# A change to a kernel

A Trainium2 kernel in raw Bass. Each change is traced through the code before it is run; then its result is given, and at the end why.

## The inputs

From the reference program:

~~~python
kernel_name = 'mk_xattn_ffn_d1_seqx_r4_10a197'
~~~

The reference program's inputs, by name, type and shape:

~~~text
x: float32 [16, 112, 256]
ctx_1024: float32 [16, 375, 256]
L0_xattn_w_sim: float32 [768]
L0_xattn_b_sim: float32 [1]
L0_xattn_W_qv: float32 [1024, 256]
L0_xattn_b_qv: float32 [256]
L0_ffn_ln1_w: float32 [4, 256]
L0_ffn_ln2_w: float32 [4, 256]
L0_ffn_wq: float32 [4, 256, 1024]
L0_ffn_wk: float32 [4, 256, 256]
L0_ffn_wv: float32 [4, 256, 256]
L0_ffn_wo: float32 [4, 1024, 256]
L0_ffn_wr: float32 [4, 256, 8]
L0_ffn_wg: float32 [4, 8, 256, 512]
L0_ffn_wu: float32 [4, 8, 256, 512]
L0_ffn_wd: float32 [4, 8, 512, 256]
~~~

## The kernel

This version passes the check below. Parts that the changes do not touch are left out, as marked.

~~~python
from contextlib import ExitStack
import concourse.bass as bass
from concourse import mybir
ALU = mybir.AluOpType
ACT = mybir.ActivationFunctionType
AX_X = mybir.AxisListType.X
F32 = mybir.dt.float32
BF16 = mybir.dt.bfloat16
U32 = mybir.dt.uint32
I32 = mybir.dt.int32
B, S, D = 16, 112, 256
CTX = 375
CR = 125
CB = CTX // CR
L, NH, NKV, HD = 4, 16, 4, 64
FF, E, TOPK = 512, 8, 2
KD = D // 128
GB = 4
GN = GB * S
# ... lines 20 to 26 left out
PARTS = ((0, 9), (9, 16))
PN = max(z - a for a, z in PARTS)
WHOLE = -(-(PARTS[0][1] * S * TOPK - E * (SLOT - 1)) // SLOT)
NT = B * S * TOPK // SLOT + E - 1
# ... lines 31 to 42 left out
C_ID, C_H = 0, 128
# ... lines 44 to 79 left out
        for part, n in ((0, 64), (1, S - 64)):
            row = 64 * part + np.arange(n)[:, None]
            c[64 * j:64 * j + n, C_ROWS + part * S:C_ROWS + part * S + S] = t[None, :] == row
            c[64 * j:64 * j + n, C_CAUSAL + part * S:C_CAUSAL + part * S + S] = np.where(t[None, :] < row, np.float32(NEG), np.float32(0))
    c[:, C_H:C_H + PN] = -0.5
    return c
class Steps:
    def __init__(self, engine, sem, base):
        self.engine, self.sem, self.base, self.n = engine, sem, base, 0
    def __call__(self, instruction):
        self.n += 1
        instruction.then_inc(self.sem, 1)
        self.engine.wait_ge(self.sem, self.base + self.n)
def xattn_ffn(nc, x, ctx_1024, w_sim, b_sim, W_qv, b_qv, ln1_w, ln2_w, wq, wk, wv, wo, wr, wg, wu, wd, const, out):
    with ExitStack() as stack:
        def sb(name, shape, dt=F32):
            return stack.enter_context(nc.sbuf_tensor(name, shape, dt))
        def sem(name):
            return stack.enter_context(nc.semaphore(name))
# ... lines 99 to 104 stand in the diff
        wd_s = arena[:, 16384:24576]
        at = [0]
        def part(width, p=128):
            at[0] += width
            assert at[0] <= 24576
            return arena[0:p, at[0] - width:at[0]]
        dec = [part(CB * D, CR).rearrange("p (c d) -> p c d", c=CB) for _ in range(DECS)]
        decT = part(KD * CTX).rearrange("p (k j) -> p k j", k=KD)
        enc = part(B * D, S).rearrange("p (b d) -> p b d", b=B)
        encT = part(8 * KD * S).rearrange("p (b k i) -> p b k i", b=8, k=KD)
        hqT = part(4 * KD * S).rearrange("p (b k i) -> p b k i", b=4, k=KD)
        ehT = part(4 * KD * S).rearrange("p (b k i) -> p b k i", b=4, k=KD)
        e3T = part(KD * S).rearrange("p (k i) -> p k i", k=KD)
        attn = [part(CTX + 1, S) for _ in range(2)]
        attnT = part(CB * S, CR).rearrange("p (c i) -> p c i", c=CB)
        wqv = part(8 * D).rearrange("p (c n) -> p c n", c=8)
        wmix = part(2 * KD * D).rearrange("p (u k n) -> p u k n", u=2, k=KD)
        res = part(B * D, S).rearrange("p (b d) -> p b d", b=B)
        bqv, w1row, scratch = (part(D, S) for _ in range(3))
# ... lines 124 to 132 left out
        wv_s = sb("wv_s", [128, KD, NKV * HD])
        wo_s = sb("wo_s", [128, 8, D])
        x_sb = sb("x_sb", [S, B, DX])
        y_in = sb("y_in", [S, 2, TOPK, D])
        xnT = sb("xnT", [128, 2, KD, TN])
        QKW = KD * (NH + NKV) * HD
        qk = sb("qk", [128, QKW + 10 * TN])
        q_flat = [qk[:, c * QKW:c * QKW + 8 * TN] for c in range(2)]
        qT = [q.rearrange("p (n t) -> p n t", n=8) for q in q_flat]
        k_flat = [qk[:, c * QKW + 8 * TN:c * QKW + 10 * TN] for c in range(2)]
        keys = [k.rearrange("p (x t) -> p x t", x=2) for k in k_flat]
        raw = qk[:, 0:KD * (NH + NKV) * HD].rearrange("p (k n) -> p k n", k=KD)
        xe = [sb(f"xe{u}", [128, DX])[:, :] for u in range(2)]
        res_l = qk[0:S, 0:B * D].rearrange("p (b d) -> p b d", b=B)
        v_s = sb("v_s", [S, GB, NKV * HD])
        parena = sb("parena", [128, NH * S])
        prob = parena[0:S, :].rearrange("q (n k) -> q n k", n=NH)
        tarena = sb("tarena", [128, NKV * GN])
        probT = tarena[0:S, :].rearrange("k (n t) -> k n t", n=NKV)
# ... lines 152 to 161 stand in the diff
        cst = sb("cst", [128, C_END])
        ident = cst[:, C_ID:C_ID + 128]
        rows_b = sb("rows_b", [128, 2, S], BF16)
        causal_b = sb("causal_b", [128, 2, S], BF16)
        low_b = sb("low_b", [S, S], BF16)
        ones_b = sb("ones_b", [S, S], BF16)
        ln1T = sb("ln1T", [128, L + 1, KD])
        ln2T = sb("ln2T", [128, L, KD])
        wr_s = sb("wr_s", [128, L, KD, E])
        wsT = sb("wsT", [128, 3, KD])
        bsim = sb("bsim", [S, 1])
        lg = sb("lg", [S, 2, E])
        top = sb("top", [S, B, 8])
        idx = sb("idx", [S, B, 8], U32)
        at[0] = 0
        route = sb("route", [S, (4 * PN * TOPK + 1) * E + PN * TOPK])
        def route_part(width):
            at[0] += width
            return route[:, at[0] - width:at[0]]
# ... lines 181 to 187 left out
        whole, over, first, jump = (sb(n, [S, E]) for n in ("whole", "over", "first", "jump"))
# ... lines 189 to 193 left out
        tef = sb("tef", [1, NK - WHOLE, 2 * E])
        tes = sb("tes", [1, NK - WHOLE])
        tew = sb("tew", [1, NK - WHOLE])
        tile_e = sb("tile_e", [1, NT], I32)
        rmax = sb("rmax", [S, NH])
        nmax = sb("nmax", [S, 2, NH])
        rsum = sb("rsum", [S, 2, NH])
        rrec = sb("rrec", [S, NH])
        gate = sb("gate", [S, 2, PN])
        er = sb("er", [128, 2, 2])
        g_tmp = sb("g_tmp", [S, GB + PN])
        ms1, r1 = sb("ms1", [S, GB]), sb("r1", [S, GB])
        ms2, r2 = sb("ms2", [S, B]), sb("r2", [S, PN])
        xsq = sb("xsq", [S, 2, D], BF16)
        ps = stack.enter_context(nc.psum_tensor("ps", [128, 8, 512], F32))
        ld_const, ld_const2, ld_xw, ld_ln = sem("ld_const"), sem("ld_const2"), sem("ld_xw"), sem("ld_ln")
        ld_dec = [sem(f"ld_dec{i}") for i in range(DECS)]
        ld_x = [sem(f"ld_x{i}") for i in range(4)]
        ld_wq = sem("ld_wq")
# ... lines 213 to 218 stand in the diff
        scattered = [sem(f"scattered{i}") for i in range(2)]
        c_bf, z_ready = sem("c_bf"), sem("z_ready")
        enc_ready, xT_done, decT_ready, encT_ready, e3_ready = (sem(n) for n in ("enc_ready", "xT_done", "decT_ready", "encT_ready", "e3_ready"))
        sim_done, max_ready, exp_done, rec_ready, attn_ready, aT_done, aT_ready, hq_done, hq_ready = (sem(n) for n in (
            "sim_done", "max_ready", "exp_done", "rec_ready", "attn_ready", "aT_done", "aT_ready", "hq_done", "hq_ready"))
        bt_top, bt_exp, bt_row, bt_col, hc_ready, wm_ready = (sem(n) for n in (
            "bt_top", "bt_exp", "bt_row", "bt_col", "hc_ready", "wm_ready"))
        eh_ready, xb_ready, p_done, r_ready, x_ready = (sem(n) for n in ("eh_ready", "xb_ready", "p_done", "r_ready", "x_ready"))
        p_v, p_qk, p_sc, p_pt, p_ot, p_wo, p_t2, p_lg, p_t1, p_rt = (sem(n) for n in (
            "p_v", "p_qk", "p_sc", "p_pt", "p_ot", "p_wo", "p_t2", "p_lg", "p_t1", "p_rt"))
        a_v, a_exp, a_pt, a_ot, a_sq1, a_xn1, a_t1, a_sq2, a_t2, a_rt = (sem(n) for n in (
            "a_v", "a_exp", "a_pt", "a_ot", "a_sq1", "a_xn1", "a_t1", "a_sq2", "a_t2", "a_rt"))
        d_rope, d_max, d_norm, d_wo, d_lg, d_x, d_yr, d_oh, d_rt, d_pos, d_te, d_out, d_gate = (sem(n) for n in (
# ... lines 232 to 238 stand in the diff
        ZP = 112
        zero = tarena[0:ZP, 0:5 * DX].rearrange("p (r d) -> p r d", r=5)
        rows = ZP * 5
        ZERO_STORES = HROWS // rows
        assert HROWS % rows == 0
        block = stack.enter_context(nc.Block())
        def bc(ap, axis, shape):
            return ap.unsqueeze(axis).to_broadcast(shape)
        def alone(engine):
            engine.sem_inc(passed, 1)
        def score_bank(b, p):
            return 2 * p if b else 2 - 2 * p
        def heads(b, p):
            n = score_bank(b, p)
            return ps[0:S, n:n + 2, 0:GN].rearrange("q n (h k) -> q n h k", k=S)
        @block.sync
        def _(sp):
            sp.dma_start(cst[:, 0:C_HEAD], const[:, 0:C_HEAD]).then_inc(ld_const, 16)
            def load_x(n):
# ... lines 258 to 281 left out
            def layer_of(a, l):
                return a[l] if isinstance(l, int) else a[bass.ds(l, 1)].rearrange("a r c -> (a r) c")
# ... lines 284 to 292 left out
            def expert_weights(l):
                for e in range(E):
                    sp.wait_ge(p_wo, l * B + e + 1)
                    for w, s, k in ((wg, wg_s, KD), (wu, wu_s, KD), (wd, wd_s, 4)):
                        src = w[l] if isinstance(l, int) else w[bass.ds(l, 1)].rearrange("a e r c -> (a e) r c")
# ... lines 298 to 310 left out
                load_dec(b)
            sp.wait_ge(st_zero, ZERO_STORES * 16)
            for u in range(2):
                sp.dma_start(sorted_y[u:u + 1, :], zero[u:u + 1, 0, 0:D]).then_inc(st_ye[u], 16)
            sp.wait_ge(r_ready, B)
            sp.dma_start(res_d, res).then_inc(st_res, 16)
            sp.wait_ge(x_ready, B)
            def layer_io(l, last):
                sp.wait_ge(st_res, 16)
                sp.wait_ge(moe_done, l + 1)
                expert_weights(l)
                if not last:
                    sp.wait_ge(p_sc, l * 32 + 4 * (NP - 2) + 4)
                    raw_weights(l + 1)
                def load_tile(T, u, peeled=False):
                    if not peeled:
                        sp.wait_ge(m_r, l * NT + T - 1)
                        alone(sp)
                    sp.dma_start(xe[u], sorted_x[bass.ds((NT - 1) * SLOT - T * SLOT, SLOT), :]).then_inc(ld_xe[u], 16)
# ... lines 330 to 335 stand in the diff
                    sp.dma_start(out[gs].rearrange("b s d -> s b d"), x_sb[:, gs, 0:D]).then_inc(st_out, 16)
                def between(piece):
                    if piece == 0:
                        sp.wait_ge(p_wo, (l + 1) * B)
                    if last:
                        gs = slice(GB * piece, GB * piece + GB)
                        sp.dma_start(res_l[:, gs, :], res_d[:, gs, :]).then_inc(ld_res, 16)
                    else:
                        out_weights(l + 1, piece)
                sp.wait_ge(scattered[0], (l + 1) * 16 * PARTS[0][1] * TOPK)
                load_tile(0, 0, True)
                load_tile(1, 1, True)
                if not last:
                    sp.wait_ge(p_v, l * NP + NP)
                    value_weights(l + 1)
                def pair(i, first=False, pieces=False):
                    for u in range(2):
# ... lines 353 to 360 stand in the diff
                    pair(i)
                sp.wait_ge(scattered[1], (l + 1) * 16 * (B - PARTS[0][1]) * TOPK)
                alone(sp)
# ... lines 364 to 370 stand in the diff
                if last:
                    for g in range(1, len(OUT_PIECES)):
                        store_rows(g)
            for l in range(L):
                layer_io(l, l == L - 1)
            sp.wait_ge(st_out, 16 * len(OUT_PIECES))
        @block.gpsimd
        def _(pool):
            pool.memset(tarena[:, :], 0.0).then_inc(z_ready, 1)
            for h in range(2):
                pool.memset(oh_b[h][:, :, :], 0.0).then_inc(z_ready, 1)
            pool.memset(x_sb[:, :, D:DX], 0.0).then_inc(z_ready, 1)
            pool.wait_ge(z_ready, 4)
            ZERO_FROM = B - ZERO_STORES
            assert ZERO_FROM >= 0
            eps = Steps(pool, g_eps, 0)
            def norm_factors(out, var, at=0):
                width = var.shape[-1]
                alone(pool)
# ... lines 390 to 405 left out
            def arrange_weights(n):
                pool.wait_ge(ld_raw, n * 16 * 2)
                alone(pool)
# ... lines 409 to 419 left out
            def gather(l, b):
                if b >= 2:
                    pool.wait_ge(d_yr, l * B + b - 1)
                alone(pool)
                for k in range(TOPK):
                    pool.indirect_dma_start(
                        out=y_in[:, b % 2, k, :], out_offset=None,
                        in_=sorted_y[0:FIRST * SLOT, :] if b < PARTS[0][1] else sorted_y,
                        in_offset=bass.IndirectOffsetOnAxis(ap=pos[:, b, k:k + 1], axis=0)).then_inc(gathered[b % 2], 16)
# ... lines 429 to 462 left out
            def scatter(h, b):
                for k in range(TOPK):
                    pool.indirect_dma_start(
                        out=sorted_x if h == 0 else sorted_x[0:HROWS - WHOLE * SLOT, :],
                        out_offset=bass.IndirectOffsetOnAxis(ap=pos_x[:, b, k:k + 1], axis=0),
                        in_=x_sb[:, b, :], in_offset=None).then_inc(scattered[h], 16)
            def scatter_first(l, a, z):
                if a == 0:
                    pool.wait_ge(d_pos, l * 2 + 1)
                    alone(pool)
                for b in range(a, z):
                    scatter(0, b)
            def move_rows(l):
# ... lines 476 to 478 left out
                alone(pool)
# ... lines 480 to 492 left out
            for i in range(-4, B + 4):
# ... lines 494 to 509 left out
                if ZERO_FROM <= i < B:
                    n = i - ZERO_FROM
                    pool.dma_start(sorted_x[rows * n:rows * n + rows, :].rearrange("(r p) d -> p r d", p=ZP), zero).then_inc(st_zero, 16)
# ... lines 513 to 525 left out
            for b in range(PARTS[0][1], B):
                i = b - PARTS[0][1]
                for k in range(TOPK):
                    pool.indirect_dma_start(
                        out=y_late[i][:, k, :], out_offset=None, in_=sorted_y,
                        in_offset=bass.IndirectOffsetOnAxis(ap=pos[:, b, k:k + 1], axis=0)).then_inc(late[i], 16)
        @block.tensor
        def _(pe):
            pe.wait_ge(ld_const, 16)
            def turn(b):
                pe.wait_ge(ld_dec[b % DECS], (b // DECS + 1) * 16)
                for k in range(KD):
                    for c in range(CB):
                        last = pe.transpose(ps[:, k, c * CR:c * CR + CR],
                                            dec[b % DECS][:, c, :].rearrange("p (m k) -> p k m", k=KD)[:, k], ident[0:CR, 0:CR])
                    last.then_inc(xT_done, 1)
                pe.wait_ge(enc_ready, b + 1)
                for k in range(KD):
                    last = pe.transpose(ps[:, 2, k * S:k * S + S],
                                        enc[:, b, :].rearrange("p (m k) -> p k m", k=KD)[:, k], ident[0:S, 0:S])
# ... lines 546 to 554 left out
            def batt_rows(m):
                pe.wait_ge(max_ready, 4 * m + 4)
                return pe.transpose(ps[0:2, 4, BT_ROW:BT_ROW + S], simmax[:, 2 * m:2 * m + 2], ident[0:S, 0:S])
            def batt_columns(m):
# ... lines 559 to 561 left out
                return pe.transpose(ps[0:S, 4, BT_COL:BT_COL + 2], batt_row, ident[0:2, 0:2])
# ... lines 563 to 570 left out
            def turn_attn(b):
                pe.wait_ge(attn_ready, b + 1)
                for c in range(CB):
                    last = pe.transpose(ps[0:CR, 4, c * S:c * S + S], attn[b % 2][:, c * CR:c * CR + CR], ident[0:S, 0:S])
# ... lines 575 to 601 left out
            def norm_turn(l, g, k, bank, at):
                if k == 0:
                    pe.wait_ge(a_xn1, l * B + 2 * g + 2)
                for u in range(2):
                    last = pe.transpose(ps[:, bank, at + u * S:at + u * S + S],
                                        xn1[:, u, :].rearrange("p (m k) -> p k m", k=KD)[:, k], ident[0:S, 0:S])
# ... lines 608 to 639 left out
            def layer(l, last_layer):
                def turn_probs(b, unit):
# ... lines 642 to 646 left out
                    for i in range(4):
                        last = pe.transpose(ps[0:S, 4 + j, i * S:i * S + S], prob[:, p * 8 + j * 4 + i, :], ident[0:S, 0:S])
# ... lines 649 to 660 left out
                def turn_x(b):
                    pe.wait_ge(d_wo, l * B + b + 1)
                    for k in range(KD):
                        last = pe.transpose(ps[:, 7, k * S:k * S + S],
                                            x_sb[:, b, 0:D].rearrange("p (m k) -> p k m", k=KD)[:, k], ident[0:S, 0:S])
# ... lines 666 to 672 left out
                def out_project(b, p):
                    pe.wait_ge(a_ot, l * 32 + 2 * b + p + 1)
                    for i in range(4):
                        last = pe.matmul(ps[0:S, 6, 0:D], oT[:, p, i * S:i * S + S], wo_s[:, 4 * p + i, :],
# ... lines 677 to 681 left out
                    N = (PARTS[h][1] - PARTS[h][0]) * TOPK
                    out_w = (N + 1) * E
                    hot = oh_b[h][:, :, :].rearrange("p a e -> p (a e)")
                    pe.matmul(ps[0:S, bank, RANKS:RANKS + out_w], ones_b[:, :], hot[:, 0:out_w], start=True, stop=False)
                    for n in range(2, N + 1):
                        pe.matmul(ps[0:S, bank, RANKS + n * E:RANKS + out_w], ones_b[:, :], hot[:, E:E + out_w - n * E],
                                  start=False, stop=False)
                    pe.matmul(ps[0:S, bank, RANKS:RANKS + out_w], low_b[:, :], hot[:, E:E + out_w], start=False, stop=True).then_inc(p_rt, 1)
                wr_l = wr_s[:, bass.ds(l, 1), :, :].rearrange("p a k e -> p (a k) e")
                def turn_tile(T, u, n, bank=5):
                    pe.wait_ge(ld_xe[u], l * 16 * TILES[u] + n * 16)
                    if not (isinstance(T, int) and T < 2):
                        pe.wait_ge(m_xT, l * NT + T)
                    for k in range(KD):
                        last = pe.transpose(ps[:, bank, k * SLOT:k * SLOT + SLOT],
                                            xe[u][:, 0:D].rearrange("p (m k) -> p k m", k=KD)[:, k], ident)
                    last.then_inc(m_tx, 1)
                def up(T, u, e, w, bank, done):
                    for k in range(KD):
# ... lines 701 to 720 stand in the diff
                    return pe.value_load(tile_e[0:1, bass.ds(T, 1)], min_val=0, max_val=E - 1)
                def early_turns(T):
                    n = l + 1
                    if T == AHEAD + 3:
                        pe.wait_ge(d_rt, l * 2 + 2)
                        for k in range(KD):
                            norm_turn(n, 0, k, 7, k * TN)
                    if T == AHEAD + 7:
                        norm_turn(n, 1, 0, 5, 256)
                    if T == AHEAD + 8:
                        pe.wait_ge(a_t1, n * B + 3)
                        norm_turn(n, 1, 1, 5, 256)
                def early_heads(T):
                    n, m = l + 1, T - AHEAD - 3
                    if m == 0:
                        pe.wait_ge(aw_ready, n + 1)
                        pe.wait_ge(a_t1, n * B + 2)
                    if 0 < m < LOADS:
                        pe.wait_ge(d_rope, n * 40 + m)
                    if 0 <= m < LOADS:
                        heads_of(n, 0, m, 7)
                def iteration(b):
                    g, odd = b // 2, b % 2
                    more = g + 1 < NP
                    if b:
# ... lines 746 to 763 left out
                        if b == B - 1:
                            pe.wait_ge(ld_mw, (l + 1) * 16 * 3 * E)
                            pe.wait_ge(d_te, l * 2 + 1)
                            e0, e1 = expert_of(0), expert_of(1)
# ... lines 768 to 801 left out
                        if odd:
                            up(1, 1, e1, wg_s, 2, m_g)
                        else:
                            for T in range(2):
                                turn_tile(T, T, 1, 1 + T)
                    if b == RANK_STEP:
                        count_rows(0, 3)
                    if b == 0:
                        pe.wait_ge(moe_done, l + 1)
                    if not odd:
                        pe.wait_ge(a_v, l * NP + g + 1)
                    if odd and g + 2 < NP:
                        pe.wait_ge(a_pt, l * 64 + b * 4 + 3)
                        for k in range(KD):
                            norm_turn(l, g + 2, k, 4, k * TN)
                    weigh(b)
                def tile(T, u, n, first=False, early=False, end=False, count=False):
                    e = expert_of(T)
                    if not first:
# ... lines 821 to 827 stand in the diff
                    if early:
                        early_turns(T)
                    up(T, u, e, wu_s, 2 * u + 1, m_u)
                    if first:
                        turn_x(B - 1)
                    if not end:
                        turn_tile(T + 1, 1 - u, n)
# ... lines 835 to 850 stand in the diff
                tile(2, 0, 2, count=True)
                tile(3, 1, 3)
                for i in range(2, WHOLE // 2):
                    pair(i)
                pe.wait_ge(d_te, l * 2 + 2)
                alone(pe)
                with pe.Fori(WHOLE // 2, AHEAD // 2) as i:
# ... lines 858 to 867 stand in the diff
                if i >= 3:
                    project(i - 3, 0)
                if i >= 0:
                    if i % 2 == 0:
                        if i:
                            contexts(i // 2 - 1)
                        batt_rows(i // 2)
                    else:
                        batt_columns(i // 2)
                    turn_attn(i)
                if i + 2 < B:
                    turn(i + 2)
                if i >= 3:
                    project(i - 3, 1)
                if i == HEAD_STEP - 1:
                    for k in range(KD):
                        norm_turn(0, 0, k, 7, k * TN)
                if i == HEAD_STEP:
                    pe.wait_ge(aw_ready, 1)
# ... lines 887 to 911 left out
        def _(act):
# ... lines 913 to 952 left out
            def square_in(l, b, first=False):
                if first:
# ... lines 955 to 966 left out
            def copy_in(l, g, k, bank, at, turned=2):
                act.wait_ge(p_t1, l * B + 2 * g + turned)
                if not isinstance(l, int):
                    alone(act)
                scale = ln1T[:, l, k:k + 1] if isinstance(l, int) else ln1T[:, bass.ds(l, 1), k]
# ... lines 972 to 984 left out
            def layer(l, last_layer):
# ... lines 986 to 988 left out
                def copy_outputs(b, p):
                    act.wait_ge(p_ot, l * 32 + 2 * b + p + 1)
                    act.activation(oT[:, p, :], ps[:, 6 + p, 0:GN], ACT.Copy).then_inc(a_ot, 1)
# ... lines 992 to 997 left out
                def copy_out(b):
                    act.wait_ge(p_t2, l * B + b + 1)
                    alone(act)
                    for k in range(KD):
                        last = act.activation(x2T[:, k, :], ps[:, 7, k * S:k * S + S], ACT.Copy,
                                              scale=ln2T[:, bass.ds(l, 1), k])
                    last.then_inc(a_t2, 1)
                def gate_exponents(h):
                    act.wait_ge(d_gate, l * 2 + h + 1)
                    n = PARTS[h][1] - PARTS[h][0]
                    act.activation(gate[:, 1, 0:n], gate[:, 0, 0:n], ACT.Exp).then_inc(a_rt, 1)
                def copy_tile(T, u, bank=5):
                    act.wait_ge(m_tx, l * NT + T + 1)
                    alone(act)
                    for k in range(KD):
                        last = act.activation(xeT[u][:, k, :], ps[:, bank, k * SLOT:k * SLOT + SLOT], ACT.Copy,
                                              scale=ln2T[:, bass.ds(l, 1), k])
                    last.then_inc(m_xT, 1)
                def tanh(T, u):
                    act.wait_ge(m_g, l * NT + T + 1)
                    act.wait_ge(m_r, l * NT + T + 1)
# ... lines 1019 to 1028 stand in the diff
                    if b:
                        copy_outputs(b - 1, 0)
                        copy_outputs(b - 1, 1)
                    if not odd and 0 < g < NP - 1:
                        for k in range(KD):
                            copy_in(l, g + 1, k, 4, k * TN)
                    if b + LEAD - 1 < B:
                        square_in(l, b + LEAD - 1)
                    if b:
                        exponents(l, b, 0)
                        exponents(l, b, 1)
                    else:
                        for u in range(2):
                            act.wait_ge(st_ye[u], l * 16 * TILES[u] + 16)
                    if not odd:
                        copy_values(l, g, 0 if b else 7)
                    copy_probs(b, 0)
                    copy_probs(b, 1)
                    if b:
# ... lines 1048 to 1067 left out
                            for k in range(KD):
                                copy_in(n, 0, k, 7, k * TN)
                    else:
                        if at == 1:
                            square_in(n, 0)
                        if at == 2:
                            norm_in(n, 0)
                        if at == 3:
                            square_in(n, 2)
                        if at == 4:
                            square_in(n, 3)
                        if at == 5:
                            norm_in(n, 1)
                        if at == 7:
                            copy_in(n, 1, 0, 5, 256, 1)
                        if at == 8:
                            copy_in(n, 1, 1, 5, 256)
                def tile(T, u, first=False, ahead=False, end=False):
                    tanh(T, u)
# ... lines 1087 to 1094 stand in the diff
                        copy_tile(T + 1, 1 - u)
                    if ahead:
                        early(T, 1)
                for b in range(B):
# ... lines 1099 to 1105 stand in the diff
                gate_exponents(1)
                with act.Fori(2, AHEAD // 2) as i:
                    tile(i * 2, 0)
                    tile(i * 2 + 1, 1)
                for T in range(AHEAD, NT):
# ... lines 1111 to 1117 stand in the diff
            act.dma_start(dec[0], ctx_1024[0].rearrange("(c p) d -> p c d", p=CR)).then_inc(ld_dec[0], 16)
            for i in range(-4, B):
                if i >= 1:
                    copy_hq(i - 1)
                if i >= 1 and i % 2:
                    batt_exponents(i // 2)
                if 0 <= i + 3 < B:
                    normalise(i + 3, 0)
                if 3 <= i < B - 1:
                    exponents_x(i + 1)
                if i >= 0:
                    copy_attn(i)
                    if i % 2:
                        copy_batt(i // 2)
                    elif i:
                        copy_contexts(i // 2 - 1)
                if 0 <= i + 2 < B:
                    copy_turned(i + 2)
                if -1 <= i < 3:
# ... lines 1137 to 1171 left out
        def _(dve):
            step = Steps(dve, dx, 0)
            def spread_of(src, b, out):
                if b:
                    dve.wait_ge(var_ready[out], b)
                alone(dve)
                step(dve.bn_stats(stats[out], src))
                alone(dve)
# ... lines 1180 to 1233 left out
            def combine(step, l, b):
                rows = [y_in[:, b % 2, k, :] for k in range(TOPK)]
                if l == L and b >= PARTS[0][1]:
                    dve.wait_ge(late[b - PARTS[0][1]], 16 * TOPK)
                    rows = [y_late[b - PARTS[0][1]][:, k, :] for k in range(TOPK)]
# ... lines 1239 to 1241 left out
                step(dve.scalar_tensor_tensor(out=row, in0=rows[0], scalar=wts[:, b, 0:1], in1=row, op0=ALU.mult, op1=ALU.add))
                dve.scalar_tensor_tensor(out=row, in0=rows[1], scalar=wts[:, b, 1:2], in1=row,
# ... lines 1244 to 1248 left out
            def rotate(step, l, g, m, bank, between=None):
# ... lines 1250 to 1253 left out
                if m == 0 and not (isinstance(l, int) and l == 0 and g == 0):
# ... lines 1255 to 1259 left out
                alone(dve)
                dve.stream_shuffle(rope[m % 2][:, :], ps[:, bank, 0:GN], [(i + 16) % 32 for i in range(32)]).then_inc(step.sem, 1)
                step.n += 1
                dve.tensor_tensor(tokens(out_c), tokens(ps[:, bank, 0:GN]), bc(cst[:, C_COS:C_COS + S], 1, [128, GB, S]), ALU.mult)
                dve.wait_ge(step.sem, step.base + step.n)
                ins = dve.tensor_tensor(tokens(rope[m % 2][:, :]), tokens(rope[m % 2][:, :]),
                                        bc(cst[:, C_SIN:C_SIN + S], 1, [128, GB, S]), ALU.mult)
                if m == 0:
                    if between and g > 1:
                        ins.then_inc(step.sem, 1)
                        step.n += 1
                        between(2 * g - 3)
                        dve.wait_ge(step.sem, step.base + step.n)
# ... lines 1273 to 1281 left out
            def layer(l, last_layer):
# ... lines 1283 to 1296 left out
                def top_two(b):
                    dve.wait_ge(d_lg, l * B + b + 1)
                    alone(dve)
                    step(dve.max(top[:, b, :], lg[:, b % 2, :]))
                    alone(dve)
# ... lines 1302 to 1336 left out
                def starts_of_first():
# ... lines 1338 to 1347 left out
                    step(dve.scalar_tensor_tensor(out=first[:, :], in0=ends[:, 0, :], scalar=float(SLOT), in1=whole[:, :],
                                                  op0=ALU.mult, op1=ALU.subtract))
                    step(dve.tensor_tensor(jump[:, :], cst[0:S, C_G:C_G + E], whole[:, :], ALU.subtract))
                    step(dve.tensor_tensor(jump[:, :], jump[:, :], first[:, :], ALU.subtract))
                def place_first(part):
# ... lines 1353 to 1362 left out
                    step(dve.tensor_tensor(rank, rank, spread(first[:, :], N), ALU.add))
# ... lines 1364 to 1449 left out
                    if odd and g + 1 < NP:
                        rotate(step, l, g + 1, 4, 2)
                    if b:
                        top_two(b - 1)
                    if l == 0 and b == 0:
                        dve.wait_ge(x_ready, B)
                        dve.sem_inc(d_x, B - LEAD)
                        dve.sem_inc(d_yr, B - LEAD)
                    if b == RANK_STEP:
                        copy_ranks(0, 3)
                        tiles_of_first()
                    if b == RANK_STEP + 1:
                        place_first(0)
                def copy_factors(T, u):
                    dve.wait_ge(m_tx, l * NT + T + 1)
                    dve.tensor_copy(er[:, u, :], xe[u][:, D + 1:D + 3]).then_inc(m_r, 1)
                def hidden(T, u):
                    inner = Steps(dve, dm, l * NT + T)
# ... lines 1468 to 1475 stand in the diff
                    dve.tensor_copy(ye[u], ps[:, 6, u * D:u * D + D]).then_inc(m_y, 1)
                def finish(b):
                    combine(step, L, b)
                    step(dve.tensor_scalar(x_sb[:, b, 0:D], x_sb[:, b, 0:D], CLIP, -CLIP, ALU.min, ALU.max))
                    if b % GB == 0:
                        dve.wait_ge(ld_res, 16 * (b // GB + 1))
                    dve.tensor_tensor(x_sb[:, b, 0:D], x_sb[:, b, 0:D], res_l[:, b, :], ALU.add).then_inc(d_out, 1)
                def early(T):
                    n, at = l + 1, T - AHEAD
                    if 3 <= at < 3 + LOADS:
                        rotate(step, n, 0, at - 3, 7)
                    if at < LEAD:
# ... lines 1488 to 1493 stand in the diff
                        top_two(B - 1)
                        choose(1)
# ... lines 1496 to 1502 stand in the diff
                copy_factors(0, 0)
# ... lines 1504 to 1509 stand in the diff
                place_second()
                tile(3, 1, 2)
                tile(4, 0, 2)
                experts_of_later()
                tile(5, 1, 3)
                gates(1)
                alone(dve)
                with dve.Fori(3, AHEAD // 2) as i:
                    pair(i)
                for T in range(AHEAD, NT - 1):
                    tile(T, T % 2, T // 2 + T % 2)
                    if last_layer and T > AHEAD:
                        finish(T - AHEAD - 1)
                    if not last_layer:
                        early(T)
# ... lines 1525 to 1530 stand in the diff
                copy_result(NT - 1, 0, NT // 2 + 1)
                if last_layer:
                    for b in range(NT - 2 - AHEAD, B):
                        finish(b)
                else:
                    dve.wait_ge(m_y, (l + 1) * NT)
                    dve.sem_inc(moe_done, 1)
                    assert step.n == (DVE_LAYER if l else DVE_FIRST), step.n
            def startup():
                dve.wait_ge(ld_const2, 16)
                dve.wait_ge(z_ready, 4)
                dve.tensor_copy(tile_e[:, WHOLE:WHOLE + E], cst[0:1, C_E:C_E + E])
            turns = Steps(dve, dv, 0)
            for i in range(-4, B):
                if i >= 1 and i % 2:
                    scale_batt(i // 2)
                if 0 <= i + 1 < B:
                    row_max(i + 1)
# ... lines 1549 to 1572 left out
            mix_weights(B - 3)
            dve.wait_ge(x_ready, LEAD)
            dve.sem_inc(d_x, LEAD)
            dve.sem_inc(d_yr, LEAD)
            add_rows(B - 3)
            mix_weights(B - 2)
            maxima(turns, 0, 0, 0)
            mix_weights(B - 1)
            add_rows(B - 2)
            maxima(turns, 0, 0, 1)
            add_rows(B - 1)
            dve.sem_inc(moe_done, 1)
            assert turns.n == DVE_LEAD
            for l in range(L):
                layer(l, l == L - 1)
RANKS = 256
OUT_PIECES = ((0, 4), (4, 8), (8, 12), (12, 14), (14, 15), (15, 16))
BT_ROW, BT_COL, BT_HC = 3 * S, 4 * S, 4 * S + 2
X_PIECES = ((0, 1), (1, 4), (4, 8), (8, B))
# ... lines 1592 to 1597 stand in the diff
        "L0_ffn_wd"]
def kernel(**inputs):
    import numpy as _np
    import concourse.bacc as _bacc
    from concourse import mybir as _mybir
    from concourse.bass_utils import run_bass_kernel_spmd as _run
    nc = _bacc.Bacc("TRN2", target_bir_lowering=False, num_devices=1)
    arrays, args = {}, []
    given = {name: _np.ascontiguousarray(inputs[name]) for name in _INS}
    given["constants"] = constants()
    for name, a in given.items():
        arrays[f"in_{name}_dram"] = a
        args.append(nc.dram_tensor(f"in_{name}_dram", a.shape, _mybir.dt.from_np(a.dtype), kind="ExternalInput").ap())
    args.append(nc.dram_tensor("out_0_dram", (B, S, D), _mybir.dt.float32, kind="ExternalOutput").ap())
    xattn_ffn(nc, *args)
    r = _run(nc, [arrays], core_ids=[0])
    return r.results[0]["out_0_dram"]
~~~

## The check

Each version is built for the chip and then run in the instruction-level simulator with its race detector on. The run must end, and the outputs must be finite and agree with the reference within bounds. A version can fail by a data race, a semaphore race, a deadlock, NaN or inf, wrong values, a read of memory that it has not written, or a refusal by the build. The simulator fills memory that was never written with NaN and refuses most reads of bytes that still belong to an earlier tile. The race detector takes semaphore waits and drains, with what follows from them, as order. Queue order serves between TensorE's matmuls and transposes, except in the row-tile case below; on another engine it does not order a compute instruction's write after an earlier compute instruction's read, whatever the distance. It also counts as data races, when nothing orders them, two engines on one PSUM bank and 32-partition quadrant, reads included; two matmuls from different row tiles of one tiling mode into one bank and quadrant; and two Pool instructions in which different Q7 cores both read or both write the same 16 partitions, the cores being counted from each operand's start partition. A wait on an engine's compute instruction covers its earlier compute instructions. Most reads of SBUF or PSUM bytes last written under another tensor's name are refused, padding included.

## Change 1, to the kernel above

~~~diff
--- before.py
+++ after.py
@@ -99,6 +99,7 @@
         sorted_x = nc.dram_tensor("sorted_x", [HROWS, DX], F32, kind="Internal").ap()
         sorted_y = nc.dram_tensor("sorted_y", [HROWS, D], F32, kind="Internal").ap()
         res_d = nc.dram_tensor("res_d", [S, B, D], F32, kind="Internal").ap()
+        hid_d = [nc.dram_tensor(f"hid_d{u}", [128, FF], F32, kind="Internal").ap() for u in range(2)]
         arena = sb("arena", [128, 3 * E * KD * FF])
         wg_s = arena[:, 0:8192]
         wu_s = arena[:, 8192:16384]
@@ -152,10 +153,12 @@
         y_late = [arena[0:S, i * TOPK * D:(i + 1) * TOPK * D].rearrange("p (k d) -> p k d", k=TOPK) for i in range(B - PARTS[0][1])]
         xeT = [sb(f"xeT{u}", [128, KD, SLOT]) for u in range(2)]
         th = parena[:, 1024:1536]
-        hid = [parena[:, 512:1024], tarena[:, 0:512]]
-        hidT = tarena[:, 512:1024].rearrange("p (c t) -> p c t", c=4)
+        hid = parena[:, 512:1024]
+        hidB = tarena[:, 0:512]
         ye = [tarena[:, 1024 + 256 * u:1280 + 256 * u] for u in range(2)]
         oT = sb("oT", [128, 2, GN])
+        hidG = [tarena[:, 512:1024], oT[:, :, :].rearrange("p a n -> p (a n)")[:, 0:512]]
+        hidT = hidG[0].rearrange("p (c t) -> p c t", c=4)
         rope = [sb(f"rope{i}", [128, GN]) for i in range(2)]
         xn1 = sb("xn1", [S, 2, D])
         x2T = sb("x2T", [128, KD, S])
@@ -213,6 +216,8 @@
         ld_wo, ld_wv, ld_mw, ld_raw, aw_ready = (sem(n) for n in ("ld_wo", "ld_wv", "ld_mw", "ld_raw", "aw_ready"))
         ld_xe = [sem(f"ld_xe{i}") for i in range(2)]
         st_ye = [sem(f"st_ye{i}") for i in range(2)]
+        st_hid = [sem(f"st_hid{i}") for i in range(2)]
+        ld_hid = [sem(f"ld_hid{i}") for i in range(2)]
         st_res, st_zero, st_out, ld_res = sem("st_res"), sem("st_zero"), sem("st_out"), sem("ld_res")
         gathered = [sem(f"gathered{i}") for i in range(2)]
         late = [sem(f"late{b}") for b in range(PARTS[0][1], B)]
@@ -232,7 +237,7 @@
             "d_rope", "d_max", "d_norm", "d_wo", "d_lg", "d_x", "d_yr", "d_oh", "d_rt", "d_pos", "d_te", "d_out", "d_gate"))
         m_tx, m_g, m_u, m_th, m_dn, moe_done = (sem(n) for n in ("m_tx", "m_g", "m_u", "m_th", "m_dn", "moe_done"))
         m_xT, m_tanh, m_hT = (sem(n) for n in ("m_xT", "m_tanh", "m_hT"))
-        m_r, m_h, m_y = (sem(n) for n in ("m_r", "m_h", "m_y"))
+        m_r, m_h, m_y, m_z = (sem(n) for n in ("m_r", "m_h", "m_y", "m_z"))
         dv, dm, dx, passed = sem("dv"), sem("dm"), sem("dx"), sem("passed")
         g_eps, g_r1, g_r2, g_rope = (sem(n) for n in ("g_eps", "g_r1", "g_r2", "g_rope"))
         var_ready, factors_ready = ([sem(f"{n}{i}") for i in ("e", "o")] for n in ("var", "factors"))
@@ -330,6 +335,22 @@
                 def store_tile(T, u):
                     sp.wait_ge(m_y, l * NT + T + 1)
                     sp.dma_start(sorted_y[bass.ds(T * SLOT, SLOT), :], ye[u]).then_inc(st_ye[u], 16)
+                def store_hidden(T, u, n):
+                    sp.wait_ge(m_z, l * (NT - 1) + T + 1)
+                    alone(sp)
+                    if not (isinstance(T, int) and T < 2):
+                        sp.wait_ge(ld_hid[u], l * HID[u] * 64 + n * 64)
+                        alone(sp)
+                    sp.dma_start(hid_d[u], hidB).then_inc(st_hid[u], 16)
+                def load_hidden(T, u, n):
+                    sp.wait_ge(st_hid[u], l * HID[u] * 16 + n * 16 + 16)
+                    alone(sp)
+                    if not (isinstance(T, int) and T < 2):
+                        sp.wait_ge(m_dn, l * NT + T - 1)
+                        alone(sp)
+                    for c in range(4):
+                        sp.dma_start(hidG[u][32 * c:32 * c + 32, :].rearrange("i (r x) -> i r x", r=4),
+                                     hid_d[u][:, c * 128:c * 128 + 128].rearrange("(r i) x -> i r x", r=4)).then_inc(ld_hid[u], 16)
                 def store_rows(g):
                     gs = slice(*OUT_PIECES[g])
                     sp.wait_ge(d_out, gs.stop)
@@ -353,8 +374,10 @@
                         load_tile(i * 2 + u + 2, u)
                         if pieces:
                             between(i * 2 + u)
-                        if not (first and u == 0):
-                            store_tile(i * 2 + u - 1, 1 - u)
+                        store_hidden(i * 2 + u, u, i)
+                        if not first:
+                            store_tile(i * 2 + u - 2, u)
+                        load_hidden(i * 2 + u, u, i)
                 pair(0, first=True, pieces=True)
                 pair(1, pieces=True)
                 for i in range(2, WHOLE // 2 - 1):
@@ -364,7 +387,11 @@
                 with sp.Fori(WHOLE // 2 - 1, NT // 2 - 1) as i:
                     pair(i)
                 load_tile(NT - 1, 0)
-                for T in range(NT - 4, NT):
+                for T in range(NT - 3, NT - 1):
+                    store_hidden(T, T % 2, T // 2)
+                    store_tile(T - 2, T % 2)
+                    load_hidden(T, T % 2, T // 2)
+                for T in range(NT - 3, NT):
                     store_tile(T, T % 2)
                     if last and T == NT - 3:
                         store_rows(0)
@@ -701,20 +728,23 @@
                         last = pe.matmul(ps[:, bank, :], xeT[u][:, k, :], w[:, bass.ds(e * 1024 + k * 512, 512)],
                                          start=(k == 0), stop=(k == KD - 1))
                     last.then_inc(done, 1)
-                def turn_hidden(T, u):
-                    pe.wait_ge(m_h, l * NT + T + 1)
-                    if not (isinstance(T, int) and T == 0):
-                        pe.wait_ge(m_hT, l * NT + T)
+                def turn_last():
+                    pe.wait_ge(m_h, l * NT + NT)
                     for c in range(4):
                         last = pe.transpose(ps[:, 4, c * SLOT:c * SLOT + SLOT],
-                                            hid[u].rearrange("p (m c) -> p c m", c=4)[:, c], ident)
+                                            hid.rearrange("p (m c) -> p c m", c=4)[:, c], ident)
                     last.then_inc(m_th, 1)
-                def down(T, u, e):
-                    pe.wait_ge(m_hT, l * NT + T + 1)
+                def down(T, u, n, e):
+                    if isinstance(T, int) and T == NT - 1:
+                        pe.wait_ge(m_hT, l + 1)
+                        rows = hidT
+                    else:
+                        pe.wait_ge(ld_hid[u], l * HID[u] * 64 + n * 64)
+                        rows = hidG[u].rearrange("p (t c) -> p c t", c=4)
                     if not (isinstance(T, int) and T == 0):
                         pe.wait_ge(m_y, l * NT + T)
                     for c in range(4):
-                        last = pe.matmul(ps[:, 6, u * D:u * D + D], hidT[:, c, :], wd_s[:, bass.ds(e * 1024 + c * D, D)],
+                        last = pe.matmul(ps[:, 6, u * D:u * D + D], rows[:, c], wd_s[:, bass.ds(e * 1024 + c * D, D)],
                                          start=(c == 0), stop=(c == 3))
                     last.then_inc(m_dn, 1)
                 def expert_of(T):
@@ -821,7 +851,6 @@
                         pe.wait_ge(m_xT, l * NT + T + 1)
                         pe.wait_ge(m_h, l * NT + T - 1)
                         up(T, u, e, wg_s, 2 * u, m_g)
-                        turn_hidden(T - 1, 1 - u)
                     if count:
                         pe.wait_ge(d_lg, (l + 1) * B)
                         count_rows(1, 7)
@@ -835,16 +864,17 @@
                     if early:
                         early_heads(T)
                     if early and end:
+                        pe.wait_ge(m_h, l * NT + NT - 1)
                         scores(l + 1, 0, 0)
-                    down(T - 1, 1 - u, expert_of(T - 1))
                     if first:
                         route_logits(B - 1)
+                    else:
+                        down(T - 2, u, n - 1 - u, expert_of(T - 2))
                 def pair(i):
                     tile(i * 2, 0, i + 1)
                     tile(i * 2 + 1, 1, i + 2)
                 for b in range(B):
                     iteration(b)
-                turn_hidden(0, 0)
                 for p in range(2):
                     out_project(B - 1, p)
                 tile(1, 1, 2, first=True)
@@ -858,10 +888,11 @@
                     pair(i)
                 for T in range(AHEAD, NT):
                     tile(T, T % 2, (T + 1) // 2 + 1, early=not last_layer, end=(T == NT - 1))
-                turn_hidden(NT - 1, 0)
+                down(NT - 2, 1, NT // 2, expert_of(NT - 2))
+                turn_last()
                 if not last_layer:
                     scores(l + 1, 0, 1)
-                down(NT - 1, 0, expert_of(NT - 1))
+                down(NT - 1, 0, 0, expert_of(NT - 1))
             for i in range(-2, B):
                 if i + 1 >= 0 and i + 1 < B:
                     similar(i + 1)
@@ -1019,10 +1050,9 @@
                     if not (isinstance(T, int) and T == 0):
                         act.wait_ge(m_h, l * NT + T)
                     act.activation(th, ps[:, 2 * u, :], ACT.Tanh, scale=er[:, u, 0:1]).then_inc(m_tanh, 1)
-                def copy_hidden(T):
-                    act.wait_ge(m_th, l * NT + T + 1)
-                    if not (isinstance(T, int) and T == 0):
-                        act.wait_ge(m_dn, l * NT + T)
+                def copy_last():
+                    act.wait_ge(m_th, l + 1)
+                    act.wait_ge(m_dn, l * NT + NT - 2)
                     act.activation(hidT, ps[:, 4, :].rearrange("p (c t) -> p c t", c=4), ACT.Copy).then_inc(m_hT, 1)
                 def iteration(b):
                     g, odd = b // 2, b % 2
@@ -1087,8 +1117,6 @@
                     if first:
                         copy_out(B - 1)
                         square_out(B - 1)
-                    else:
-                        copy_hidden(T - 1)
                     if ahead:
                         early(T, 0)
                     if not end:
@@ -1099,7 +1127,6 @@
                     iteration(b)
                 copy_outputs(B - 1, 0)
                 copy_outputs(B - 1, 1)
-                copy_hidden(0)
                 tile(1, 1, first=True)
                 tile(2, 0)
                 tile(3, 1)
@@ -1111,7 +1138,7 @@
                     tile(T, T % 2, ahead=not last_layer, end=(T == NT - 1))
                 if not last_layer:
                     exponents(l + 1, 0, 0, 0, 2)
-                copy_hidden(NT - 1)
+                copy_last()
                 if not last_layer:
                     exponents(l + 1, 0, 0, 2, 8)
                     exponents(l + 1, 0, 1)
@@ -1468,8 +1495,14 @@
                     dve.wait_ge(m_tanh, l * NT + T + 1)
                     inner(dve.scalar_tensor_tensor(out=th, in0=th, scalar=1.0, in1=ps[:, 2 * u, :], op0=ALU.add, op1=ALU.mult))
                     dve.wait_ge(m_u, l * NT + T + 1)
-                    dve.scalar_tensor_tensor(out=hid[u], in0=th, scalar=er[:, u, 1:2], in1=ps[:, 2 * u + 1, :],
+                    dve.scalar_tensor_tensor(out=hid, in0=th, scalar=er[:, u, 1:2], in1=ps[:, 2 * u + 1, :],
                                              op0=ALU.mult, op1=ALU.mult).then_inc(m_h, 1)
+                def blocks(T, u, n):
+                    dve.wait_ge(m_h, l * NT + T + 1)
+                    if not (isinstance(T, int) and T == 0):
+                        dve.wait_ge(st_hid[1 - u], l * HID[1 - u] * 16 + n * 16)
+                    dve.transpose(hidB.rearrange("p (c j k) -> p c k j", c=4, k=4),
+                                  hid.rearrange("p (c i k) -> p c k i", c=4, k=4)).then_inc(m_z, 1)
                 def copy_result(T, u, n):
                     dve.wait_ge(m_dn, l * NT + T + 1)
                     dve.wait_ge(st_ye[u], l * 16 * TILES[u] + n * 16)
@@ -1488,6 +1521,7 @@
                         rows_in(step, n, at)
                 def tile(T, u, n, first=False, count=False):
                     hidden(T, u)
+                    blocks(T, u, n)
                     copy_factors(T + 1, 1 - u)
                     if first:
                         take_logits(B - 1)
@@ -1496,7 +1530,8 @@
                     if count:
                         copy_ranks(1, 7)
                         tiles_of_second()
-                    copy_result(T - 1, 1 - u, n)
+                    if not first:
+                        copy_result(T - 2, u, n - u)
                 def pair(i):
                     tile(i * 2, 0, i)
                     tile(i * 2 + 1, 1, i + 1)
@@ -1504,6 +1539,7 @@
                 hidden(0, 0)
                 copy_factors(1, 1)
                 add_attention(B - 1)
+                blocks(0, 0, 0)
                 tile(1, 1, 1, first=True)
                 factors(1)
                 tile(2, 0, 1, count=True)
@@ -1525,6 +1561,7 @@
                 hidden(NT - 1, 0)
                 if not last_layer:
                     maxima(step, l + 1, 0, 0)
+                copy_result(NT - 3, 0, NT // 2)
                 copy_result(NT - 2, 1, NT // 2)
                 if not last_layer:
                     maxima(step, l + 1, 0, 1)
@@ -1592,6 +1629,7 @@
 HEAD_STEP = B - LOADS
 RANK_STEP = PARTS[0][1] + 1
 AHEAD = NT - 9
+HID = (NT // 2, NT // 2)
 assert AHEAD > FIRST and AHEAD % 2 == 0
 _INS = ["x", "ctx_1024", "L0_xattn_w_sim", "L0_xattn_b_sim", "L0_xattn_W_qv", "L0_xattn_b_qv", "L0_ffn_ln1_w",
         "L0_ffn_ln2_w", "L0_ffn_wq", "L0_ffn_wk", "L0_ffn_wv", "L0_ffn_wo", "L0_ffn_wr", "L0_ffn_wg", "L0_ffn_wu",
~~~

### Trace

1. Hunks in order.
- DRAM `hid_d[0..1]`, [128, 512] fp32.
- `hid` becomes one buffer, parena 512:1024. `hidB` is tarena 0:512. `hidG[0]` is tarena 512:1024 (also `hidT`), and `hidG[1]` is the first 512 columns of oT.
- Semaphores `st_hid[2]`, `ld_hid[2]`, `m_z`.
- SP: `store_hidden`, `load_hidden`, a reordered `pair` and tail.
- PE: `turn_hidden` shrinks to `turn_last`; `down` reads `hidG` and lags two tiles; a wait on m_h before `scores(l + 1, 0, 0)`.
- ACT: `copy_hidden` shrinks to `copy_last`.
- DVE: `blocks` is new; `copy_result` lags two tiles.
- `HID = (NT // 2, NT // 2)`.

2. Constants. With `xeT` of SLOT columns against a 128 identity, SLOT is 128. NT = 16·112·2/128 + 7 = 35, WHOLE = ceil(1000/128) = 8, AHEAD = 26, HID = (17, 17). Tiles 0..33 take the DRAM path, 17 even and 17 odd; tile 34 takes `turn_last`. m_z rises 34 per layer, matching `l * (NT - 1)`.

3. Is the data map right? `blocks` makes hidB[32r+i, 128c+4j+k] = hid[32r+j, 128c+4i+k], one 32×32 block per (c, k), as the Trainium skill's VectorE page describes: independently transposed blocks. The load puts hidB[32r+i, 128c+x] at hidG[32c+i, 128r+x]. With x = 4j+k, t = 32r+j and p = 32c+i, hidG[p, 4t+k] = hid[t, 4p+k]. `rows[:, c]` is therefore [p, t] = hid[t, 4p+c], exactly what the old transpose of `"p (m c) -> p c m"` gave. The four loads cover partitions 0..127 whole. wd_s is unchanged, so the product is the same.

4. Operand legality. `blocks` is SBUF to SBUF with one input, free extents 4·4·32 on 128 partitions, both multiples of 32. The DMA steps partitions only in dim 0 on the SBUF side; the other steps are on the DRAM side. The stationary operand has step 4 within the partition. The skill does not say whether the transpose accepts a three-level free pattern; nothing printed contradicts it.

5. Counts on st_hid and ld_hid. SP tile T = 2i+u uses n = i. Store 2 waits ld_hid[0] ≥ 64, and store 32 waits 16·64. Each load brings 4·16 = 64. PE: tile(2,0,2) calls down(0,0,1); tile(3,1,3) calls down(1,1,1); a middle tile(20,0,11) calls down(18,0,10), needing loads 0..18, ten. tile(34,0,18) calls down(32,0,17), and the tail calls down(33,1,17). All equal T//2+1. Could a later load fill a count early? Store T+2 waits the complete ld_hid total before its load is issued, so no.

6. hidB reuse. blocks(1) waits st_hid[0] ≥ 16, blocks(2) st_hid[1] ≥ 16, blocks(33), n = 17, st_hid[0] ≥ 272: always the store of T−1. Across layers, blocks(0) has no such wait, but DVE has already waited m_dn for down(34), and PE had waited for both last loads, which follow their stores. This also covers hid_d.

7. hid is single now: does hidden(T+1) overwrite it while blocks(T) reads? On DVE, queue order does not order a write after a read. `inner(...)` on the first instruction of hidden(T+1) comes after blocks(T) and is waited on, which covers earlier DVE instructions. The read after write in blocks is closed by `dve.wait_ge(m_h, l * NT + T + 1)`.

8. hidG reuse. load_hidden(T) waits m_dn ≥ T−1, that is down(T−2) done, same u. `copy_last` waits m_dn ≥ 33, downs 0..32, so hidG[0]'s last load and read are over. down(34) waits m_hT ≥ l+1.

9. oT against attention. The last oT reads are `out_project(B - 1, p)`. The first load into hidG[1] follows m_z 2, which follows m_u of tile 1, issued on PE after both projections. In the next layer `copy_outputs` waits p_ot from PE contexts issued after down(33). Both sides close.

10. tarena against probT. blocks(0) moved behind `add_attention(B - 1)`, whose body is left out, so whether that call orders blocks(0) after the PE reads of probT has to come from elsewhere. hidden(0) waits m_u of tile 0, issued during iteration B−1, and may precede `weigh(B - 1)`. The result of add_attention(B−1) needs out_project(B−1), which waits a_ot, which waits p_ot of the context products; it must read that PSUM result after p_wo to be correct at all. So the probT reads are finished. In the next layer copy_probs follows PE transposes issued after down(34).

11. Waits lost with turn_hidden. PE once waited m_h ≥ T there. up(T) on banks 2u, 2u+1 needs only hidden(T−2), kept by `m_h ≥ T - 1`. `scores(l + 1, 0, 0)` writes banks 2 and 3, which hidden(33) reads: the new wait for m_h ≥ l·35+34 closes it. scores(l+1,0,1), on banks 0 and 1, follows turn_last, which waits m_h 35. turn_last writes bank 4, last used by attention probabilities that ACT copied long before tanh of later tiles.

12. Bank 6. down(T) waits m_y ≥ T, so copy_result(T−1) is done. down(0), without that wait, now comes in tile 2, behind turn_x's d_wo wait and the d_lg wait; the earlier place of route_logits(B−1) is therefore harmless whichever bank it uses.

13. ye slots. copy_result(T−2, u, n−u): T=2 gives n=1, T=3 gives 1, T=20 gives 10 for tile 18, T=33 gives 16 for tile 31. The tail gives 17, 17, 18. With the initial increment of one, each is T//2+1.

14. Deadlock? SP at T waits blocks(T), then m_y T−1, then m_dn T−1. DVE tile T does hidden, blocks, copy_factors(T+1), copy_result(T−2). PE tile T does up, turn T+1, down(T−2), which needs load_hidden(T−2), issued two SP turns earlier; xe of T+1 was loaded a turn earlier. SP covers 0..5 in Python, 6..31 in the loop, then 32 and 33; stores 30, 31, then 32..34 follow once each. Tail: DVE hidden(34), maxima after scores, copy_result(32) after down(32); then PE down(33) waits m_y 33, turn_last, copy_last, down(34). No cycle.

15. Early prob writes. exponents heads 0..1 fill columns 0:224, clear of hid. Heads 2..7 reach 896 and come after copy_last, which waits m_th, so turn_last has read hid. Heads 8..15 overlap th only after its last reader.

16. Early gathers need tiles below FIRST stored; FIRST ≤ 25. store_tile(24) occurs in SP turn 26, fed by DVE tile 26 before early(26). It closes even at the limit. Pool waits are left out.

17. Forecast: no fault found. The riskiest new access is the DMA into oT and tarena behind attention. It is held by m_z behind m_u and add_attention, with reuse held by `sp.wait_ge(m_dn, l * NT + T - 1)`. What remains open is the builder's acceptance of the strided DVE transpose and waits in unprinted lines. A pass is expected.

Verdict before the run: it passes the check (chance of passing: 80 in 100).

### Result

The version passed the check. It also gave the right result on a Trainium2 chip.

## Why change 1 passed

A near version failed with a data race:

~~~text
PsumBankConflict: PSUM bank conflict (core 0): PE WRITE(ps) and the earlier DVE READ(ps) both use PSUM bank 2, partitions 0-31, and nothing orders them: the earlier instruction is DVE instruction #859 and engine PE is only synchronized with DVE instructions through #858.
[cut]
~~~

From that version to this one:

~~~diff
--- before.py
+++ after.py
@@ -865,4 +865,5 @@
                         early_heads(T)
                     if early and end:
+                        pe.wait_ge(m_h, l * NT + NT - 1)
                         scores(l + 1, 0, 0)
                     if first:
~~~

The change removes `turn_hidden(T - 1, 1 - u)` from the PE's `tile`. That call did more than transpose. In tile 34 its `pe.wait_ge(m_h, l * NT + T + 1)` also held the PE until `hidden(33)` was done. `hidden(33)` has u = 1 and reads `ps[:, 2 * u, :]` and `ps[:, 2 * u + 1, :]`, banks 2 and 3. `score_bank(0, 0)` gives 2, so `scores(l + 1, 0, 0)` writes the same two banks.

The remaining wait in tile 34, `pe.wait_ge(m_h, l * NT + T - 1)`, reaches 33 and covers `hidden(0)` to `hidden(32)` only. The new `pe.wait_ge(m_h, l * NT + NT - 1)` asks for 34 and so includes `hidden(33)`.

The near version lacks exactly this line. Its message reports a PE write and an earlier DVE read on bank 2, with the PE synchronized one DVE instruction short. The message names no source lines; the pair is likely `scores(l + 1, 0, 0)` against the first `scalar_tensor_tensor` of `hidden(33)`.

The deciding rule, in the message and the Trainium skill's PSUM page, is that two engines on one bank and quadrant need an order. The skill page says the hardware does not arbitrate and raises `PSUM_COLLISION`; the near version on a chip is not run.

The trace in hindsight. The forecast was right. Step 11 decided it: it asked which waits left with `turn_hidden`, put `scores(l + 1, 0, 0)` on banks 2 and 3 against `hidden(33)`, and closed it with the wait for 34. The last step ranked the DMA into oT and tarena as riskier, while the near run failed at step 11's place.



Step 10 rested on the left-out body of `add_attention`, step 15 partly on left-out exponent waits, and step 16 on left-out Pool waits. The pass settles for the build and simulator the doubt of step 4 about the strided DVE transpose; the chip run gave the right result with it too.

To carry over. When a change removes or moves a PE block that waited on another engine, list what that wait also protected, and check each later PE write to the PSUM banks that engine reads, especially at the last tile where the next layer's work begins.
